# A change to a kernel

A Trainium2 kernel in raw Bass. Each change is traced through the code before it is run; then its result is given, and at the end why.

## The inputs

From the reference program:

~~~python
kernel_name = 'mk_gnn_preln_d4_gnn_r16_9e0f8b'
~~~

The reference program's inputs, by name, type and shape:

~~~text
x: float32 [6250, 96]
src: int32 [100000]
dst: int32 [100000]
L0_gnn_qW: float32 [96, 96]
L0_gnn_kW: float32 [96, 96]
L0_gnn_vW: float32 [96, 96]
L1_gnn_W: float32 [96, 96]
L1_gnn_b: float32 [96]
L3_gnn_W1: float32 [96, 96]
L3_gnn_b1: float32 [96]
L3_gnn_W2: float32 [96, 96]
L3_gnn_b2: float32 [96]
~~~

## The kernel

This version passes the check below. Parts that the changes do not touch are left out, as marked.

~~~python
from contextlib import ExitStack
import concourse.bass as bass
from concourse import mybir
ALU = mybir.AluOpType
ACT = mybir.ActivationFunctionType
AX = mybir.AxisListType
F32, F16, BF16, F8 = mybir.dt.float32, mybir.dt.float16, mybir.dt.bfloat16, mybir.dt.float8e4
I32, U16, U8 = mybir.dt.int32, mybir.dt.uint16, mybir.dt.uint8
P = 128
NODES, EDGES, D, HEADS = 6250, 100000, 96, 4
DH = D // HEADS
TILES = -(-NODES // P)
LAST = NODES - (TILES - 1) * P
GROUP = 2 * P
GROUPS = -(-NODES // GROUP)
# ... lines 16 to 18 left out
RUN = 36
TWOS_RUN = RUN // 2
EVEN = TILES // 4 * 4
NORMED = 4
CAP = P * RUN
SCAN = 125
COLS = EDGES // SCAN
STRIDE = 16
CHUNK = 5
CHUNKS = GROUPS // CHUNK
# ... lines 29 to 31 left out
EARLY = (CHUNKS - 1) * CHUNK
# ... lines 33 to 38 left out
BODIES = TILES // RING
# ... lines 40 to 48 left out
EPS_LN, EPS_ATT, EPS_MSG = 1e-5, 1e-8, 1e-7
STEPS, ALPHA, BETA = 10, 0.1, 0.9
THETA = BETA ** STEPS + ALPHA * sum(BETA ** i for i in range(STEPS))
class Sig:
    def __init__(self, k, name, start=0):
        self.sem = k.top.enter_context(k.nc.semaphore(name))
        self.base = start
# ... lines 56 to 58 left out
    def at(self, n):
        return self.base + n
class Again(Sig):
    def __init__(self, k, old, n):
        self.sem, self.base = old.sem, n
# ... lines 64 to 68 left out
    def at(self, X, e):
        return X * self.per + (e + 1 + self.base)
class Kernel:
    def __init__(self, nc, top):
        self.nc, self.top, self.sigs = nc, top, []
        self.v, self.a, self.pe, self.pool, self.sp = nc.vector, nc.scalar, nc.tensor, nc.gpsimd, nc.sync
    def sig(self, name, start=0):
        return Sig(self, name, start)
    def buf(self, ctx, name, shape, dt):
        return ctx.enter_context(self.nc.sbuf_tensor(name, shape, dt))
    def bank(self, ctx, name, dt=F32):
        return ctx.enter_context(self.nc.psum_tensor(name, [P, 2048 // mybir.dt.size(dt)], dt))
    def settle(self, eng):
        eng.sem_inc(self.spare.sem, 1)
# ... lines 83 to 88 left out
def tiles_of(b):
    return slice(b * RING, (b + 1) * RING)
def signals(k):
    k.spare = k.sig("spare")
# ... lines 93 to 101 stand in the diff
    k.bound_in = k.sig("bound_in")
    k.rows_t, k.rows_sb, k.kv_zero = (k.sig(x) for x in ("rows_t", "rows_sb", "kv_zero"))
    k.rows_out = [k.sig(f"rows_out{h}") for h in range(2)]
    k.prepared = k.sig("prepared")
    k.bt, k.val, k.counted, k.before, k.same, k.prod, k.ranked, k.rank, k.hot_r, k.placed, k.slots_out = (
        k.sig(x) for x in ("bt", "val", "counted", "before", "same", "prod", "ranked", "rank", "hot_r", "placed",
                           "slots_out"))
    k.codes, k.decoded, k.planes = k.sig("codes"), k.sig("decoded"), k.sig("planes")
    k.base1, k.full_s, k.full_ps, k.filled_s = (k.sig(x) for x in ("base1", "full_s", "full_ps", "filled_s"))
    attention_signals(k)
    k.most_s, k.most_ps, k.verdict = (k.sig(x) for x in ("most_s", "most_ps", "verdict"))
def constants_and_loads(k, x_in, dst_in, ws):
# ... lines 114 to 119 stand in the diff
        pool.iota(k.count1[:], [[1, P]], base=1, channel_multiplier=0,
                  allow_small_or_imprecise_dtypes=True).then_inc(k.const_raw.sem, 1)
        pool.wait_ge(k.const_raw.sem, k.const_raw.at(1))
        pool.affine_select(out=k.ident[:], in_=k.ident[:], compare_op=ALU.not_equal, fill=1.0, base=0,
                           pattern=[[-1, P]], channel_multiplier=1)
        pool.affine_select(out=k.tri[:], in_=k.ones[:], compare_op=ALU.is_gt, fill=0.0, base=0,
# ... lines 126 to 136 left out
    def scalar():
# ... lines 138 to 142 left out
        for b_, w, bias in zip(k.wl, (w1, w31, w32), (b1, b31, b32)):
            a.dma_start(b_[0:D, :], w).then_inc(k.params_in.sem, 16)
            a.dma_start(b_[D:D + 1, :], bias.rearrange("(a n) -> a n", a=1)).then_inc(k.params_in.sem, 16)
    gpsimd(), vector(), scalar(), sync()
def load_edges(k, src_in, dst_in):
    v, a, pe, pool, sp = k.v, k.a, k.pe, k.pool, k.sp
    with ExitStack() as ctx:
        below = k.buf(ctx, "below", [SCAN, GROUPS], F32)
# ... lines 151 to 166 stand in the diff
            some = k.dall[:].rearrange("p (e s) -> p e s", s=STRIDE)[:, :, 0]
            v.tensor_tensor(less[:], under(some, GROUPS), over(bound[:], COLS // STRIDE), ALU.is_lt).then_inc(k.below.sem, 1)
            v.wait_ge(k.below.sem, k.below.at(1))
            v.tensor_reduce(below[:], less[:], AX.X, ALU.add).then_inc(k.below.sem, 1)
            v.wait_ge(k.first_ps.sem, k.first_ps.at(1))
# ... lines 172 to 178 stand in the diff
                    norm.scale(turn - 2)
                if 1 <= turn <= NORMED:
                    norm.variance(turn - 1)
                if turn < NORMED:
                    norm.center(turn)
        def tensor():
            pe.wait_ge(k.consts.sem, k.consts.at(1))
# ... lines 186 to 192 stand in the diff
            for g in range(early):
                load(a, g, k.ed, dst_in)
            for turn in range(NORMED + 1):
                if turn >= 1:
                    norm.deviation(turn - 1)
                if turn < NORMED:
                    norm.square(turn)
                for g in range(early + a_turn * turn, min(early + a_turn * (turn + 1), GROUPS)):
                    load(a, g, k.ed, dst_in)
        def sync():
            sp.wait_ge(k.first.sem, k.first.at(2))
            for g in range(GROUPS):
# ... lines 205 to 216 stand in the diff
        self.mean, self.var, self.rstd = k.col
    def center(self, b):
        k, v, t = self.k, self.k.v, tiles_of(b)
        v.tensor_reduce(self.mean[:, t], k.X[:, t, :], AX.X, ALU.add).then_inc(k.ln_sum.sem, 1)
        v.wait_ge(k.ln_sum.sem, k.ln_sum.at(b + 1))
        v.tensor_scalar(self.mean[:, t], self.mean[:, t], 1.0 / D, None, ALU.mult).then_inc(k.ln_mean.sem, 1)
        v.wait_ge(k.ln_mean.sem, k.ln_mean.at(b + 1))
        v.tensor_tensor(k.H[:, t, :], k.X[:, t, :], over(self.mean[:, t], D), ALU.subtract).then_inc(k.ln_cen.sem, 1)
    def square(self, b):
        k, a, t = self.k, self.k.a, tiles_of(b)
        a.wait_ge(k.ln_cen.sem, k.ln_cen.at(b + 1))
        a.square(k.T[:, t, :], k.H[:, t, :]).then_inc(k.ln_sq.sem, 1)
    def variance(self, b):
# ... lines 230 to 241 stand in the diff
        v.reciprocal(self.rstd[:, t], self.rstd[:, t]).then_inc(k.ln_rstd.sem, 1)
        v.wait_ge(k.ln_rstd.sem, k.ln_rstd.at(b + 1))
        v.scalar_tensor_tensor(k.H[:, t, :], k.H[:, t, :], 0.0, over(self.rstd[:, t], D),
# ... lines 245 to 251 stand in the diff
    def __init__(self, k, spare):
        super().__init__(k)
        self.spare = spare
    def of(self, turn):
        b = NORMED + turn // self.STEPS
        return (b, turn % self.STEPS) if b < BODIES else (None, None)
    def columns(self, turn):
        k, v = self.k, self.k.v
        b, step = self.of(turn)
        if step == 1:
# ... lines 262 to 275 stand in the diff
        if step is None:
            return
        if step == 3:
            return self.deviation(b)
        tiles = range(RING * b, RING * b + RING)
        if step == 0:
            for t in tiles:
                x = a.activation(k.H[:, t, :], k.X[:, t, :], ACT.Copy, accum_out=self.mean[:, t:t + 1])
            x.then_inc(k.ln_sum.sem, 1)
        if step == 1:
            a.wait_ge(k.ln_mean.sem, k.ln_mean.at(b + 1))
            for t in tiles:
                x = a.activation(k.H[:, t, :], k.X[:, t, :], ACT.Identity, bias=self.mean[:, t:t + 1])
            x.then_inc(k.ln_cen.sem, 1)
        if step == 2:
# ... lines 291 to 297 stand in the diff
                x = a.activation(k.H[:, t, :], k.H[:, t, :], ACT.Relu, scale=self.rstd[:, t:t + 1])
# ... lines 299 to 305 stand in the diff
        for turn in range(BODIES + 2):
            if turn >= 2:
                norm.scale(turn - 2)
# ... lines 309 to 313 left out
        for turn in range(BODIES + 1):
# ... lines 315 to 320 left out
class Linear:
    def __init__(self, k, ctx, name, src, w, cols, bias, finish):
        self.k, self.src, self.w, self.cols, self.finish = k, src, w, cols, finish
        self.rows_in = D + 1 if bias else D
# ... lines 325 to 351 left out
    def outputs(self, i, eng):
        k = self.k
        for j in range(RING):
            t = RING * i + j
            eng.wait_ge(k.lin_mm.sem, k.lin_mm.at(t + 1))
# ... lines 357 to 361 left out
def linear(k, name, src, w, cols, bias, eng, finish):
    with ExitStack() as ctx:
        lin = Linear(k, ctx, name, src, w, cols, bias, finish)
# ... lines 365 to 370 left out
        def scalar_and_finish():
            for i in range(BODIES):
                lin.copies(i)
                if eng is k.a and i:
                    lin.outputs(i - 1, k.a)
            if eng is k.a:
# ... lines 377 to 381 left out
        if eng is k.v:
# ... lines 383 to 386 left out
class Folded:
# ... lines 388 to 425 left out
    def output(self, b, h):
        k, n = self.k, 2 * b + h
        j0, j1 = self.PARTS[h]
        eng, finish = self.finish[b // BODIES]
        eng.wait_ge(k.lin_mm.sem, k.lin_mm.at(n + 1))
# ... lines 431 to 444 left out
class Projection:
    PAIR = 2
    def __init__(self, k, ctx):
        self.k = k
        k.q2 = k.H[:].bitcast(F16)
# ... lines 450 to 455 left out
    def squares(self):
# ... lines 457 to 459 left out
        pe.matmul(self.turned[:, 0:3 * D], k.ones[0:D, :], self.w2[:], start=True, stop=True).then_inc(k.q_unit_ps.sem, 1)
    def roots(self):
# ... lines 462 to 468 left out
        a.sqrt(unit[:], unit[:]).then_inc(k.q_root.sem, 1)
    def units(self):
# ... lines 471 to 473 left out
        v.tensor_scalar(unit[:].bitcast(I32), unit[:].bitcast(I32), EXPONENT, None, ALU.bitwise_and).then_inc(k.q_unit.sem, 1)
# ... lines 475 to 490 left out
        pool.memset(k.kv[:, TILES:BTILES, :, :], 0.0).then_inc(k.kv_zero.sem, 1)
# ... lines 492 to 494 left out
    def transposes(self, g):
# ... lines 496 to 498 left out
        pe.wait_ge(k.ln_h.sem, k.ln_h.at(self.tiles(g)[-1] // RING + 1))
        for n, t in enumerate(self.tiles(g)):
            x = pe.transpose(self.turned[0:D, n * P:(n + 1) * P], k.H[:, t, :], k.ident[:])
# ... lines 502 to 521 left out
    def high(self, g):
        k, a = self.k, self.k.a
        a.wait_ge(k.lin_mm.sem, k.lin_mm.at(g + 1))
        a.wait_ge(k.x_plus.sem, k.x_plus.at(self.tiles(g)[-1] // RING + 1))
# ... lines 526 to 534 left out
    def end(self):
        k = self.k
        for e in (k.v, k.a, k.pe, k.pool, k.sp):
            e.wait_ge(k.q_lo.sem, k.q_lo.at(GROUPS))
            e.wait_ge(k.q_per.sem, k.q_per.at(5))
            e.wait_ge(k.kv_zero.sem, k.kv_zero.at(2))
        for s in (k.lin_tr, k.lin_copied, k.lin_mm):
            s.base += GROUPS
def load_slot_rows(k, tile, e):
    g0 = (e % CHUNKS) * CHUNK
    part, g0 = (0, g0) if g0 < EARLY else (1, g0 - EARLY)
# ... lines 546 to 548 left out
def bucket_edges(k, projection):
    v, a, pe, pool, sp = k.v, k.a, k.pe, k.pool, k.sp
    with ExitStack() as ctx:
        of_rows = k.rows[:].rearrange("p h c i e -> p (h c i e)")
        ti, valid, rel = (of_rows[:, 2 * i * GROUPS * RUN:2 * (i + 1) * GROUPS * RUN].bitcast(dt).rearrange(
            "p (g r) -> p g r", r=RUN) for i, dt in enumerate((I32, F32, F32)))
        base = k.buf(ctx, "base", [P, GROUPS], F32)
# ... lines 556 to 567 left out
        before = [k.buf(ctx, f"before{i}", [P, TILES, 2], BF16) for i in range(2)]
# ... lines 569 to 571 left out
        parts = ((0, EARLY), (EARLY, GROUPS))
        rows16 = [k.buf(ctx, f"rows16_{h}", [P, 2, BTILES, g1 - g0], F16) for h, (g0, g1) in enumerate(parts)]
        identh = k.buf(ctx, "identh", [P, P], F16)
        warm = k.buf(ctx, "warm", [P, 1], F32)
# ... lines 576 to 580 left out
        half_d, lower = (spare[:, (2 + i) * GROUPS * RUN:(3 + i) * GROUPS * RUN].bitcast(I32).rearrange(
# ... lines 582 to 590 left out
        norm = LateNorm(k, flat(k.ed[:])[:, 0:RING * D].bitcast(F32).rearrange("p (t d) -> p t d", d=D))
# ... lines 592 to 598 left out
        def vector():
            projection.squares()
            v.tensor_scalar(count0_2[:], over(k.count1[:], 2), 1.0, None, ALU.subtract)
# ... lines 602 to 607 stand in the diff
            v.tensor_scalar(half_d, k.ed[:], P, 8, ALU.bitwise_and, ALU.logical_shift_left)
            projection.roots()
            v.wait_ge(k.prepared.sem, k.prepared.at(1))
            v.tensor_scalar(valid, rel, float(GROUP - 1), None, ALU.is_le).then_inc(k.prepared.sem, 1)
# ... lines 612 to 619 left out
            v.scalar_tensor_tensor(lower, lower, float(FIRST_D * P), k.es[:], ALU.add, ALU.add).then_inc(k.prepared.sem, 1)
            v.wait_ge(k.prepared.sem, k.prepared.at(7))
            v.tensor_copy(tile_odd[:, :, 0:2 * RUN - 1], tile0[:, :, 1:2 * RUN]).then_inc(k.prepared.sem, 1)
            v.wait_ge(k.prepared.sem, k.prepared.at(8))
# ... lines 624 to 641 stand in the diff
            v.tensor_reduce(k.filled[:], pc[0:1, 0:2], AX.X, ALU.add).then_inc(k.filled_s.sem, 1)
        def decode(h):
            of = slice(*parts[h])
# ... lines 645 to 658 left out
        def planes(h):
            of = slice(*parts[h])
            bits = placed[:, :, of].bitcast(U16)
            v.wait_ge(k.decoded.sem, k.decoded.at(2 * h + 1))
            v.tensor_copy(k.slots[:, 0, :, of], rows16[h][:, 0, :, :]).then_inc(k.planes.sem, 1)
            v.tensor_scalar(k.slots[:, 2, :, of], second[:, :, of], 1.0, None, ALU.max).then_inc(k.planes.sem, 1)
            v.tensor_scalar(k.slots[:, 1, :, of], bits, 11, HIGH_D - 1, ALU.logical_shift_right,
                            ALU.bitwise_and).then_inc(k.planes.sem, 1)
            v.tensor_scalar(k.slots[:, 3, :, of], bits, 7, LOW_D - 1, ALU.logical_shift_right,
                            ALU.bitwise_and).then_inc(k.planes.sem, 1)
# ... lines 669 to 701 left out
                                count0_2[:].unsqueeze(1).to_broadcast([P, third // 2, P, 2]),
                                ranks[:, r0:r0 + third // 2, :, :], ALU.is_equal).then_inc(k.hot_r.sem, 1)
        def gpsimd():
# ... lines 705 to 712 stand in the diff
                    tensor_rank(turn - 1)
                if turn < GROUPS:
                    tensor_count(turn)
# ... lines 716 to 720 left out
                if turn > EARLY:
                    turn_early(turn - EARLY - 1)
# ... lines 723 to 727 left out
            pe.matmul(pc[0:1, 0:2], k.ones[:, 0:1], k.full[:], start=True, stop=True).then_inc(k.full_ps.sem, 1)
# ... lines 729 to 774 left out
        def scalar():
            for turn in range(GROUPS + 1):
# ... lines 777 to 782 left out
                if turn < GROUPS:
                    a.wait_ge(k.counted.sem, k.counted.at(turn + 1))
                    if turn >= 2:
# ... lines 786 to 791 stand in the diff
                    a.activation(placed[:, 0:TILES, g:g + 1], po[:, 0:TILES].unsqueeze(2), ACT.Copy).then_inc(k.slots_out.sem, 1)
                if turn < GROUPS:
                    projection.high(turn)
                i = turn - EARLY - 1
                if 0 <= 8 * i < n_early:
# ... lines 797 to 803 stand in the diff
            of = k.slot_rows[0:m, h * n_early + n0:h * n_early + n1, :].rearrange("p (x i) e -> p i x e", i=2)
            for i in range(2):
                sp.dma_start(to[i][0:m, n0 // 2:n1 // 2, :], of[:, i, :, :]).then_inc(k.rows_out[h].sem, 16)
# ... lines 807 to 818 left out
        for e in (v, a, pe, pool, k.sp):
            e.wait_ge(k.rows_out[0].sem, k.rows_out[0].at(64))
            e.wait_ge(k.planes.sem, k.planes.at(8))
            e.wait_ge(k.filled_s.sem, k.filled_s.at(1))
def attention_signals(k):
# ... lines 824 to 833 left out
    k.added, k.added2 = k.sig("added"), k.sig("added2")
    k.row_out, k.col_out = ([Beat(k, f"at_{x}{b}", n) for b in range(2)] for x, n in (("row_out", 16 * CHUNKS + 16), ("col_out", 16)))
    k.out_c = Beat(k, "at_out_c", 2 * UP)
    k.av_set = k.sig("av_set")
def attention_and_adjacency(k, ctx):
# ... lines 839 to 858 left out
    bits = rowsum[:].bitcast(I32)
# ... lines 860 to 895 left out
    def sync_step(X, c, first=False, chunks=CP):
# ... lines 897 to 967 left out
    def vector_step(X, c, first=False, chunks=CP):
# ... lines 969 to 1010 left out
    def gpsimd_step(X, c, first=False, chunks=CP):
# ... lines 1012 to 1065 left out
    def tensor_step(X, c, first=False, chunks=CP):
# ... lines 1067 to 1082 left out
    def exponent(X, e):
# ... lines 1084 to 1086 left out
        a.activation(wv[i][:, :, D:D + HEADS], sc[i][:].rearrange("p (g h) -> p g h", h=HEADS), ACT.Exp,
                     scale=k.score_unit[:]).then_inc(k.exped.sem, 1)
# ... lines 1089 to 1110 left out
    def scalar_step(X, c, first=False, chunks=CP):
# ... lines 1112 to 1124 left out
    def paired(eng, step, lag=LAG, meanwhile=None):
        for c in range(lag):
            step(0, c, first=True)
        with eng.Fori(0, PAIRS - 1) as X:
            for c in range(lag, CP):
                step(X, c)
            for c in range(lag):
                step(X + 1, c)
        for c in range(lag, last_chunks + lag + 1):
            step(PAIRS - 1, c, chunks=last_chunks)
            if meanwhile and c == last_chunks + 1:
                meanwhile()
    def vector():
# ... lines 1138 to 1147 left out
        v.tensor_scalar(k.filled[:], k.filled[:], float(EDGES), None, ALU.is_equal).then_inc(k.most_s.sem, 1)
# ... lines 1149 to 1159 left out
        norm.scale(0)
    def first_norm():
        t = tiles_of(0)
# ... lines 1163 to 1166 left out
    def gpsimd():
        paired(pool, gpsimd_step)
        pool.wait_ge(k.normed.sem, k.normed.at(PAIRS - 1, last_tiles - 1))
        for b in range(1, BODIES):
            t = tiles_of(b)
            pool.tensor_tensor(k.X[:, t, :], k.X[:, t, :], k.R[:, t, :], ALU.add).then_inc(k.added2.sem, 1)
    def scalar():
        paired(a, scalar_step, meanwhile=lambda: norm.square(0))
        norm.deviation(0)
        a.wait_ge(k.ln_h.sem, k.ln_h.at(1))
        a.activation(k.T[:, tiles_of(0), :], k.H[:, tiles_of(0), :], ACT.Exp).then_inc(k.exps.sem, 1)
    norm = Norm(k)
# ... lines 1179 to 1184 left out
def verdict(k):
    v, pe = k.v, k.pe
    with ExitStack() as ctx:
# ... lines 1188 to 1199 left out
        return k.nc.values_load(fits[0:1, 0:1], min_val=0, max_val=1)
def dense_signals(k):
    k.ring_in = [k.sig(f"ring{r}") for r in range(RING)]
    k.used, k.free, k.done = k.sig("used", RING - 1), k.sig("free", RING), k.sig("done", RING)
    k.w2_set, k.unit_root, k.shrunk = (k.sig(x) for x in ("w2_set", "unit_root", "shrunk"))
    k.u_set, k.exps, k.prods, k.hi, k.res, k.lo, k.hi2, k.res2, k.lo2 = (
        k.sig(x) for x in ("u_set", "exps", "prods", "hi", "res", "lo", "hi2", "res2", "lo2"))
    k.low, k.sums, k.den_ok, k.inv, k.msg = (k.sig(x) for x in ("low", "sums", "den_ok", "inv", "msg"))
    k.agg = k.sig("agg", 1)
    k.deg0, k.deg_sqrt, k.deg_rec, k.deg_end = (k.sig(x) for x in ("deg0", "deg_sqrt", "deg_rec", "deg_end"))
    k.begun, k.part = k.sig("begun"), k.sig("part")
    k.z_sum, k.uf, k.u_hi, k.u_res, k.u_ready = (k.sig(x) for x in ("z_sum", "uf", "u_hi", "u_res", "u_ready"))
    k.ended, k.scaled = k.sig("ended"), k.sig("scaled")
    k.unit, k.unit_ps, k.per_unit = (k.sig(x) for x in ("unit", "unit_ps", "per_unit"))
    k.x_out = k.sig("x_out")
def edge_signals(k):
    k.e_all, k.e_in, k.e_ix, k.e_row = (k.sig(x) for x in ("e_all", "e_in", "e_ix", "e_row"))
    k.e_rel, k.e_hot = k.sig("e_rel", 1), k.sig("e_hot", 1)
    k.e_sum, k.e_acc = k.sig("e_sum", 1), k.sig("e_acc", 1)
# ... lines 1219 to 1221 left out
class Blocks:
# ... lines 1223 to 1261 left out
    def sync(self, ended=None, early=0):
        n = len(self.U) * BODIES
        for i in range(n):
            self.loads(i, 0 if i else early)
# ... lines 1266 to 1278 left out
def softmax_dense(k, ps, bank, Y, Ua):
    v, a, pe = k.v, k.a, k.pe
    with ExitStack() as ctx:
# ... lines 1282 to 1287 left out
        norm = Norm(k)
# ... lines 1289 to 1293 left out
        def vector():
# ... lines 1295 to 1310 left out
            for i in range(BODIES):
                v.wait_ge(k.agg.sem, k.agg.at(i))
                tiles = tiles_of(i)
                for h, (j0, j1) in enumerate(Folded.PARTS):
# ... lines 1315 to 1322 left out
                    den, num, eps, inverse = (x[:, j0:j1] for x in (dn[:, :, 0, :], dn[:, :, 1, :], e[:], inv[:]))
# ... lines 1324 to 1332 left out
                    v.tensor_tensor(num, num, eps, ALU.add).then_inc(k.msg.sem, 1)
# ... lines 1334 to 1356 left out
        def remainders(b):
            t = tiles_of(b)
# ... lines 1359 to 1362 left out
        def scalar():
            for b in range(BODIES):
                t = tiles_of(b)
                if b:
                    a.wait_ge(k.ln_h.sem, k.ln_h.at(b + 1))
                    a.activation(k.T[:, t, :], k.H[:, t, :], ACT.Exp).then_inc(k.exps.sem, 1)
# ... lines 1369 to 1375 left out
                a.activation(U[:, t, D:2 * D], k.T[:, t, :], ACT.Copy, scale=LO)
                a.wait_ge(k.res2.sem, k.res2.at(b + 1))
                a.activation(U[:, t, 3 * D:4 * D], Y[:, t, :], ACT.Copy, scale=LO).then_inc(k.lo2.sem, 1)
# ... lines 1379 to 1383 left out
        def scalar_sums():
            for i in range(BODIES):
                for j in range(RING):
                    a.wait_ge(k.free.sem, k.free.at(RING * i + j + 1 - RING))
                    a.wait_ge(k.done.sem, k.done.at(RING * i + j + 1))
                    a.activation(lo[:, j, :, :], halves(ps[j])[:, :, 1, :], ACT.Copy, scale=1.0 / LO).then_inc(k.low.sem, 1)
                tiles = tiles_of(i)
                a.wait_ge(k.deg0.sem, k.deg0.at(i + 1))
                a.sqrt(k.rc[:, tiles], k.rc[:, tiles]).then_inc(k.deg_sqrt.sem, 1)
# ... lines 1393 to 1399 left out
                a.activation(Ua[:, tiles, D:2 * D], k.T[:, tiles, :], ACT.Copy, scale=LO).then_inc(k.u_ready.sem, RING)
# ... lines 1401 to 1434 left out
        scalar(), vector(), scalar_sums(), tensor(), blocks.sync(early=1), first_loads()
# ... lines 1436 to 1444 left out
def degree_columns(k, unit, rc_is_there=False):
    v, a = k.v, k.a
    columns = (k.g, k.dinv) if rc_is_there else (k.g, k.dinv, k.rc)
    def vector():
# ... lines 1449 to 1452 left out
        for n, t in enumerate(columns):
            v.wait_ge(k.deg_sqrt.sem, k.deg_sqrt.at(n + 1))
            v.reciprocal(t[:], t[:]).then_inc(k.deg_rec.sem, 1)
        v.wait_ge(k.deg_rec.sem, k.deg_rec.at(len(columns)))
# ... lines 1457 to 1462 left out
    def scalar():
        for n, t in enumerate(columns):
            a.wait_ge(k.deg0.sem, k.deg0.at(n + 1))
            a.sqrt(t[:], t[:]).then_inc(k.deg_sqrt.sem, 1)
# ... lines 1467 to 1469 left out
def relu_to_h(k):
    return lambda t, ps: k.a.activation(k.H[:, t, :], ps, ACT.Relu)
def relu_add_to_x(k):
    return lambda t, ps: k.v.scalar_tensor_tensor(k.X[:, t, :], ps, 0.0, k.X[:, t, :], ALU.max, ALU.add)
def begin(k, b):
    v, t = k.v, tiles_of(b)
    v.wait_ge(k.ln_h.sem, k.ln_h.at(b + 1))
    v.scalar_tensor_tensor(k.T[:, t, :], k.H[:, t, :], SCALE, over(k.rc[:, t], D), ALU.mult, ALU.mult).then_inc(k.begun.sem, 1)
    v.wait_ge(k.begun.sem, k.begun.at(b + 1))
    v.tensor_scalar(k.H[:, t, :], k.T[:, t, :], ALPHA, None, ALU.mult).then_inc(k.part.sem, 1)
def end_appnp(k, b):
    v, t = k.v, tiles_of(b)
    v.tensor_tensor(k.T[:, t, :], k.T[:, t, :], over(k.out[:, t], D), ALU.mult).then_inc(k.ended.sem, 1)
    v.wait_ge(k.ended.sem, k.ended.at(b + 1))
    v.tensor_tensor(k.X[:, t, :], k.X[:, t, :], k.T[:, t, :], ALU.add).then_inc(k.ln_x.sem, 1)
    v.wait_ge(k.ln_x.sem, k.ln_x.at(b + 1))
class Unit:
# ... lines 1487 to 1494 left out
    def sums(self):
        k, pe = self.k, self.k.pe
        pe.wait_ge(k.w2_set.sem, k.w2_set.at(1))
        pe.matmul(self.bank[:, 0:D], k.ones[0:D + 1, :], self.w2[:], start=True, stop=True).then_inc(k.unit_ps.sem, 1)
# ... lines 1499 to 1502 left out
    def root(self):
        k, a = self.k, self.k.a
        a.wait_ge(k.unit.sem, k.unit.at(1))
        a.sqrt(self.unit[:], self.unit[:]).then_inc(k.unit_root.sem, 1)
    def power(self):
        k, v, unit = self.k, self.k.v, self.unit
        v.wait_ge(k.unit_root.sem, k.unit_root.at(1))
        v.tensor_scalar(unit[:].bitcast(I32), unit[:].bitcast(I32), EXPONENT, None, ALU.bitwise_and).then_inc(k.unit.sem, 1)
# ... lines 1511 to 1514 left out
def appnp_and_convolutions(k, ctx, ps, bank, Ua, out):
# ... lines 1516 to 1523 left out
    norm = Norm(k)
    last = STEPS - 1
# ... lines 1526 to 1528 left out
            sp.wait_ge(k.done.sem, k.done.at(RING * n["at"] + r + 1 - RING))
            k.settle(sp)
            sp.dma_start(k.ring[r][:, 0:WIDE], k.t_d[RING * n["body"] + r, :, :]).then_inc(k.ring_in[r].sem, 16)
    def products(n):
        for r in range(RING):
            pe.wait_ge(k.free.sem, k.free.at(RING * n["at"] + r + 1 - RING))
            pe.wait_ge(k.ring_in[r].sem, k.ring_in[r].at(16 * n["at"] + 16))
            k.settle(pe)
            w = k.ring[r][:, 0:WIDE].bitcast(F8).rearrange("p (g e h) -> p g e h", e=P, h=2)
            for t in range(TILES):
                if r == 0 and t == TILES - RING:
                    pe.wait_ge(k.u_ready.sem, k.u_ready.at(TILES * n["step"] + TILES))
# ... lines 1541 to 1544 left out
    def rows(n):
        for j in range(RING):
# ... lines 1547 to 1552 left out
            v.scalar_tensor_tensor(uf[j][:], z[:, j, :], k.g[:, tile], flat(k.H[:, tile, :]), ALU.mult,
# ... lines 1554 to 1557 left out
    def copies(n):
        for j in range(RING):
# ... lines 1560 to 1563 left out
            a.activation(lo[:, j, :], ps[j][:, D:2 * D], ACT.Copy, scale=1.0 / LO).then_inc(k.low.sem, 1)
# ... lines 1565 to 1569 left out
            a.activation(flat(n["next"][:, tile, D:2 * D]), res[j][:], ACT.Copy, scale=LO).then_inc(k.u_ready.sem, 1)
    def numbers(eng):
        def bodies(step, U, Un, first=0):
            if eng is pe:
                pe.wait_ge(k.u_ready.sem, k.u_ready.at(TILES * step + TILES - RING))
                k.settle(pe)
            with eng.Fori(first, BODIES) as i:
                yield {"step": step, "body": i, "at": step * BODIES + i, "this": U, "next": Un}
        yield from bodies(0, Ua, Ub, 1 if eng in (pe, sp) else 0)
        with eng.Fori(0, last // 2) as s:
            yield from bodies(2 * s + 1, Ub, Ua)
            yield from bodies(2 * s + 2, Ua, Ub)
    def last_numbers():
        return [{"step": last, "body": b, "at": last * BODIES + b, "this": Ub} for b in range(BODIES)]
# ... lines 1584 to 1589 left out
    def last_rows():
        for n in last_numbers():
            b = n["body"]
            t = tiles_of(b)
            for j in range(RING):
# ... lines 1595 to 1598 left out
                v.scalar_tensor_tensor(k.T[:, RING * b + j, :], z[:, j, :], k.g[:, RING * b + j:RING * b + j + 1],
                                       k.H[:, RING * b + j, :], ALU.mult, ALU.add).then_inc(k.uf.sem, 1)
            v.wait_ge(k.uf.sem, k.uf.at(RING * n["at"] + RING))
# ... lines 1602 to 1604 left out
            norm.scale(b)
            v.wait_ge(k.ln_h.sem, k.ln_h.at(b + 1))
            v.scalar_tensor_tensor(UD[:, t, :], k.H[:, t, :], SCALE, over(k.dinv[:, t], D), ALU.mult,
# ... lines 1608 to 1616 left out
    def last_copies():
        for n in last_numbers():
            b = n["body"]
            t = tiles_of(b)
            for j in range(RING):
# ... lines 1622 to 1624 left out
                a.activation(lo[:, j, :], ps[j][:, D:2 * D], ACT.Copy, scale=1.0 / LO).then_inc(k.low.sem, 1)
# ... lines 1626 to 1630 left out
            a.activation(Ua[:, t, D:2 * D], k.T[:, t, :], ACT.Copy, scale=LO).then_inc(k.lo.sem, 1)
# ... lines 1632 to 1644 left out
    of_all = STEPS * BODIES
# ... lines 1646 to 1650 left out
    folded = Folded(k, bank, k.T, k.wl[1:3], k.agg, [
        (a, lambda t, sums: a.activation(k.H[:, t, :], sums, ACT.Relu)),
# ... lines 1653 to 1667 left out
    def vector():
        for i in range(both):
            b, t, second = i % BODIES, tiles_of(i % BODIES), i >= BODIES
# ... lines 1671 to 1688 left out
            else:
                v.wait_ge(k.lin_out.sem, k.lin_out.at(2 * i + 2))
                v.tensor_tensor(UD[:, t, :], k.H[:, t, :], over(k.dinv[:, t], D), ALU.mult).then_inc(k.scaled.sem, 1)
# ... lines 1692 to 1696 left out
    def scalar():
        for i in range(both):
            b, t = i % BODIES, tiles_of(i % BODIES)
            for j in range(RING):
                a.wait_ge(k.free.sem, k.free.at(RING * i + j + 1 - RING))
                a.wait_ge(k.done.sem, k.done.at(RING * i + j + 1))
                a.activation(lo[:, j, :], ps[j][:, D:2 * D], ACT.Copy, scale=1.0 / LO).then_inc(k.low.sem, 1)
# ... lines 1704 to 1707 left out
            if i < BODIES:
# ... lines 1709 to 1711 left out
                a.activation(Ub[:, t, D:2 * D], k.T[:, t, :], ACT.Copy, scale=LO).then_inc(k.lo2.sem, 1)
# ... lines 1713 to 1743 left out
class Edges:
    def __init__(self, k, ctx, src_in, dst_in):
        self.k = k
        self.src = k.buf(ctx, "e_src", [SCAN, COLS], I32)
        self.dst = k.buf(ctx, "e_dst", [SCAN, COLS], I32)
        self.ix = k.buf(ctx, "e_ixb", [SCAN, 2], I32)
# ... lines 1750 to 1777 left out
    def sum(self, loads, key, width, attend=False):
# ... lines 1779 to 1804 left out
        def vector():
            v.memset(self.acc[:, :, 0:width], 0.0).then_inc(k.e_zero.sem, 1)
            v.wait_ge(k.e_zero.sem, k.e_zero.at(1))
            with v.Fori(0, COLS) as e:
# ... lines 1809 to 1816 left out
                with v.Fori(0, TILES) as b:
# ... lines 1818 to 1822 left out
                    v.tensor_scalar(self.rel[:], self.rel[:], float(P), None, ALU.subtract).then_inc(k.e_rel.sem, 1)
# ... lines 1824 to 1828 left out
        def scalar():
            with a.Fori(0, COLS) as e:
                a.wait_ge(k.e_clip.sem, k.e_clip.at(e + 1))
                a.activation(self.msg[:, D:D + HEADS], self.sc[:], ACT.Exp).then_inc(k.e_exp.sem, 1)
# ... lines 1833 to 1848 left out
                       (k.e_acc, TILES)):
            s.base += per * COLS
        for e in (v, a, pe, pool, k.sp):
# ... lines 1852 to 1858 stand in the diff
    q_d = k.nc.dram_tensor("e_qkv", [TILES * P, 3 * D], F32).ap()
    v.memset(k.X[:, TILES - 1, :], 0.0).then_inc(k.x_zero.sem, 1)
# ... lines 1861 to 1867 left out
    v.wait_ge(k.ln_h.sem, k.ln_h.at(0))
    v.tensor_tensor(k.X[:], k.X[:], k.H[:], ALU.add).then_inc(k.x_plus.sem, 1)
    for e in (v, a, k.pe):
        e.wait_ge(k.x_plus.sem, k.x_plus.at(BODIES + 1))
    with ExitStack() as ctx:
        qkv = k.buf(ctx, "e_allb", [P, TILES, 3 * D], F32)
        linear(k, "e_qkv_lin", k.H, k.wq, 3 * D, False, a, lambda t, ps: a.activation(qkv[:, t, :], ps, ACT.Copy))
# ... lines 1875 to 1878 left out
    with ExitStack() as ctx:
        E = Edges(k, ctx, src_in, dst_in)
        wide = E.wide
        def step(ins, n=1):
# ... lines 1883 to 1887 left out
        step(v.tensor_scalar(den, E.acc[:, :, D:D + HEADS], EPS_ATT, None, ALU.add))
        step(v.reciprocal(den, den))
        for h in range(HEADS):
            step(v.tensor_tensor(k.T[:, :, h * DH:(h + 1) * DH], E.acc[:, :, h * DH:(h + 1) * DH],
                                 den[:, :, h:h + 1].to_broadcast([P, TILES, DH]), ALU.mult))
        v.tensor_copy(k.odeg[:, 0:TILES], E.acc[:, :, AV - 1])
        step(v.tensor_tensor(k.X[:], k.X[:], k.T, ALU.add))
        layernorm(k)
        a.wait_ge(k.ln_h.sem, k.ln_h.at(0))
        a.activation(wide[:, :, 0:D], k.H[:], ACT.Exp).then_inc(k.exps.sem, 1)
        k.exps.base += 1
        v.wait_ge(k.exps.sem, k.exps.at(0))
        v.tensor_tensor(wide[:, :, D:2 * D], k.H[:], wide[:, :, 0:D], ALU.mult)
# ... lines 1901 to 1906 left out
        step(v.tensor_scalar(m, den, 0.5, None, ALU.max))
        step(v.reciprocal(m, m))
        step(v.tensor_tensor(m, m, num, ALU.mult))
        step(v.tensor_tensor(m, m, e, ALU.add))
        v.tensor_tensor(k.T, m, k.H[:], ALU.add)
        step(v.tensor_copy(k.ideg[:], E.acc[:, :, 2 * D]))
# ... lines 1913 to 1923 left out
        for s in range(STEPS):
            E.publish(E.u_d, k.T)
            E.sum([(E.u_d, E.dst, E.msg[:, 0:D])], E.src, D)
            step(v.tensor_tensor(k.T, E.acc[:, :, 0:D], over(k.g[:], D), ALU.mult))
            v.tensor_tensor(k.T, k.T, k.H[:], ALU.add).then_inc(k.e_rows.sem, 1)
# ... lines 1929 to 1933 left out
        k.ln_x.base += BODIES
        layernorm(k)
        v.wait_ge(k.ln_h.sem, k.ln_h.at(0))
        for name, w, eng, finish in (("e_l3a", k.wl[1], a, relu_to_h), ("e_l3b", k.wl[2], v, relu_add_to_x)):
            v.tensor_tensor(k.T, k.H[:], over(k.dinv[:], D), ALU.mult).then_inc(k.e_rows.sem, 1)
            E.publish(E.u_d, k.T)
            E.sum([(E.u_d, E.src, E.msg[:, 0:D])], E.dst, D)
            step(v.tensor_tensor(k.T, k.T, E.acc[:, :, 0:D], ALU.add))
            step(v.tensor_tensor(k.T, k.T, over(k.dinv[:], D), ALU.mult))
            for x in (k.pe, a):
                x.wait_ge(k.e_rows.sem, k.e_rows.at(0))
            linear(k, name, k.T, w, D, True, eng, finish(k))
    store_x(k, out)
def gnn(nc, x_in, src_in, dst_in, qw, kw, vw, w1, b1, w31, b31, w32, b32, out):
    with ExitStack() as top:
        k = Kernel(nc, top)
# ... lines 1950 to 1953 left out
        k.rows_d = [nc.dram_tensor(f"slot_rows_d{h}", [-(-BTILES // TURN[h]) * TURN[h], n, 2, P], F16).ap()
                    for h, n in enumerate((EARLY, CHUNK))]
        k.c_d = nc.dram_tensor("adjacency", [BTILES, P, WIDE], U8).ap()
        k.t_d = nc.dram_tensor("adjacency_t", [BTILES, P, WIDE], U8).ap()
        k.X = k.buf(top, "X", [P, TILES, D], F32)
        k.H = k.buf(top, "H", [P, TILES, D], F32)
        k.R = k.buf(top, "T", [P, BTILES, D], F32)
        k.T = k.R[:, 0:TILES, :]
        k.ident = k.buf(top, "ident", [P, P], F32)
        k.identb = k.buf(top, "identb", [P, P], BF16)
        k.count1 = k.buf(top, "count1", [P, P], BF16)
        k.pid = k.buf(top, "pid", [P, 2], F32)
# ... lines 1966 to 1971 stand in the diff
        k.most = k.buf(top, "most_all", [P, 1], F32)
        k.full = k.buf(top, "full", [P, 2], F32)
        k.fits = k.buf(top, "fits", [1, 1], I32)
        k.filled = k.buf(top, "filled", [1, 1], F32)
        k.col = [k.buf(top, f"col{i}", [P, TILES], F32) for i in range(3)]
        k.aT = [k.buf(top, f"aT{i}", [P, RING * P], F32) for i in range(2)]
        k.wq = k.buf(top, "wq", [D, 3 * D], F32)
        k.wl = [k.buf(top, f"wl{i}", [D + 1, D], F32) for i in range(3)]
        with ExitStack() as ctx:
# ... lines 1981 to 1985 left out
            k.v_unit = k.buf(ctx, "v_unit", [P, 1], F32)
            k.bound = k.buf(ctx, "bound", [P, 2], F32)
# ... lines 1988 to 1993 stand in the diff
                for e in (v, a, pe, pool, sp):
                    e.wait_ge(k.params_in.sem, k.params_in.at(16 * 9))
# ... lines 1996 to 1999 left out
        k.rc, k.out, k.g, k.dinv, k.dinv_out = (
            k.buf(top, x, [P, TILES], F32) for x in ("col_rc", "col_out", "col_g", "col_dinv", "col_dinv_out"))
        before = [s.base for s in k.sigs]
        with nc.If(dense > 0):
            dense_layers(k, out)
        for s, base in zip(k.sigs, before):
# ... lines 2006 to 2026 left out
~~~

## The check

Each version is built for the chip and then run in the instruction-level simulator with its race detector on. The run must end, and the outputs must be finite and agree with the reference within bounds. A version can fail by a data race, a semaphore race, a deadlock, NaN or inf, wrong values, a read of memory that it has not written, or a refusal by the build. The simulator fills memory that was never written with NaN and refuses most reads of bytes that still belong to an earlier tile. The race detector takes semaphore waits and drains, with what follows from them, as order. Queue order serves between TensorE's matmuls and transposes, except in the row-tile case below; on another engine it does not order a compute instruction's write after an earlier compute instruction's read, whatever the distance. It also counts as data races, when nothing orders them, two engines on one PSUM bank and 32-partition quadrant, reads included; two matmuls from different row tiles of one tiling mode into one bank and quadrant; and two Pool instructions in which different Q7 cores both read or both write the same 16 partitions, the cores being counted from each operand's start partition. A wait on an engine's compute instruction covers its earlier compute instructions. Most reads of SBUF or PSUM bytes last written under another tensor's name are refused, padding included.

## Change 1, to the kernel above

~~~diff
--- before.py
+++ after.py
@@ -93,9 +93,8 @@
     k.const_raw, k.consts, k.ident_b = k.sig("const_raw"), k.sig("consts"), k.sig("ident_b")
     k.x_zero, k.dall_in, k.x_in, k.params_in = (k.sig(x) for x in ("x_zero", "dall_in", "x_in", "params_in"))
     k.below, k.first_ps, k.first, k.edges_in = (k.sig(x) for x in ("below", "first_ps", "first", "edges_in"))
-    k.ln_x, k.ln_sum, k.ln_mean, k.ln_cen, k.ln_sq, k.ln_var, k.ln_vare, k.ln_std, k.ln_rstd, k.ln_h = (
-        k.sig(x) for x in ("ln_x", "ln_sum", "ln_mean", "ln_cen", "ln_sq", "ln_var", "ln_vare", "ln_std", "ln_rstd",
-                           "ln_h"))
+    k.ln_x, k.ln_sum, k.ln_mean, k.ln_cen, k.ln_sq, k.ln_var, k.ln_std, k.ln_rstd, k.ln_h = (
+        k.sig(x) for x in ("ln_x", "ln_sum", "ln_mean", "ln_cen", "ln_sq", "ln_var", "ln_std", "ln_rstd", "ln_h"))
     k.lin_tr, k.lin_copied, k.lin_mm, k.lin_out = (k.sig(x) for x in ("lin_tr", "lin_copied", "lin_mm", "lin_out"))
     k.x_plus, k.q_unit, k.q_unit_ps, k.q_root, k.q_scaled, k.q_per, k.q_hi, k.q_lo = (
         k.sig(x) for x in ("x_plus", "q_unit", "q_unit_ps", "q_root", "q_scaled", "q_per", "q_hi", "q_lo"))
@@ -114,6 +113,7 @@
     v, a, pool, sp = k.v, k.a, k.pool, k.sp
     def gpsimd():
         pool.memset(k.ones[:], 1.0)
+        pool.memset(k.eps[:], EPS_LN)
         pool.memset(k.ident[:], 0.0)
         pool.iota(k.pid[:], [[P, 2]], base=1, channel_multiplier=1, allow_small_or_imprecise_dtypes=True)
         pool.iota(k.dpid[:], [[P, 2]], base=FIRST_D, channel_multiplier=1, allow_small_or_imprecise_dtypes=True)
@@ -151,16 +151,17 @@
         bound = k.buf(ctx, "below_bound", [SCAN, GROUPS], F32)
         less = k.buf(ctx, "less", [SCAN, GROUPS, COLS // STRIDE], BF16)
         first_f = k.buf(ctx, "first_fb", [1, GROUPS], F32)
-        first = k.buf(ctx, "first", [1, GROUPS], I32)
         pc = k.bank(ctx, "pc")
         norm = Norm(k)
-        early = 4
-        a_turn = 5
+        early = 5
+        a_turn = 4
         def gpsimd():
             pool.iota(bound[:], [[GROUP, GROUPS]], base=0, channel_multiplier=0,
                       allow_small_or_imprecise_dtypes=True).then_inc(k.bound_in.sem, 1)
             for b in range(NORMED):
-                add_h(k, b)
+                pool.wait_ge(k.ln_h.sem, k.ln_h.at(b + 1))
+                t = tiles_of(b)
+                pool.tensor_tensor(k.X[:, t, :], k.X[:, t, :], k.H[:, t, :], ALU.add).then_inc(k.x_plus.sem, 1)
         def vector():
             v.wait_ge(k.dall_in.sem, k.dall_in.at(16))
             v.wait_ge(k.bound_in.sem, k.bound_in.at(1))
@@ -172,7 +173,7 @@
             v.tensor_scalar(first_f[:], pc[0:1, 0:GROUPS], float(STRIDE), float(EDGES - CAP + STRIDE), ALU.mult,
                             ALU.min).then_inc(k.first.sem, 1)
             v.wait_ge(k.first.sem, k.first.at(1))
-            v.tensor_scalar(first[:], first_f[:], -float(STRIDE), 0.0, ALU.add, ALU.max).then_inc(k.first.sem, 1)
+            v.tensor_scalar(k.first_edge[:], first_f[:], -float(STRIDE), 0.0, ALU.add, ALU.max).then_inc(k.first.sem, 1)
             v.wait_ge(k.x_in.sem, k.x_in.at(32))
             for turn in range(NORMED + 2):
                 if turn >= 2:
@@ -186,7 +187,7 @@
             pe.wait_ge(k.below.sem, k.below.at(2))
             pe.matmul(pc[0:1, 0:GROUPS], k.ones[0:SCAN, 0:1], below[:], start=True, stop=True).then_inc(k.first_ps.sem, 1)
         def load(eng, g, buf_, arr):
-            at = eng.value_load(first[0:1, g:g + 1], min_val=0, max_val=EDGES - CAP)
+            at = eng.value_load(k.first_edge[0:1, g:g + 1], min_val=0, max_val=EDGES - CAP)
             eng.dma_start(buf_[:, g, :], arr[bass.ds(at, CAP)].rearrange("(p r) -> p r", p=P)).then_inc(k.edges_in.sem, 16)
         def scalar():
             a.wait_ge(k.first.sem, k.first.at(2))
@@ -205,12 +206,7 @@
                 load(sp, g, k.es, src_in)
         gpsimd(), vector(), tensor(), scalar(), sync()
         for e in (v, a, pe, pool, sp):
-            e.wait_ge(k.edges_in.sem, k.edges_in.at(32 * GROUPS))
             e.wait_ge(k.ln_h.sem, k.ln_h.at(NORMED))
-def add_h(k, b):
-    k.pool.wait_ge(k.ln_h.sem, k.ln_h.at(b + 1))
-    t = tiles_of(b)
-    k.pool.tensor_tensor(k.X[:, t, :], k.X[:, t, :], k.H[:, t, :], ALU.add).then_inc(k.x_plus.sem, 1)
 class Norm:
     def __init__(self, k):
         self.k = k
@@ -230,12 +226,10 @@
         k, v, t = self.k, self.k.v, tiles_of(b)
         v.wait_ge(k.ln_sq.sem, k.ln_sq.at(b + 1))
         v.tensor_reduce(self.var[:, t], k.T[:, t, :], AX.X, ALU.add).then_inc(k.ln_var.sem, 1)
-        v.wait_ge(k.ln_var.sem, k.ln_var.at(b + 1))
-        v.tensor_scalar(self.var[:, t], self.var[:, t], 1.0 / D, EPS_LN, ALU.mult, ALU.add).then_inc(k.ln_vare.sem, 1)
     def deviation(self, b):
         k, a, t = self.k, self.k.a, tiles_of(b)
-        a.wait_ge(k.ln_vare.sem, k.ln_vare.at(b + 1))
-        a.sqrt(self.rstd[:, t], self.var[:, t]).then_inc(k.ln_std.sem, 1)
+        a.wait_ge(k.ln_var.sem, k.ln_var.at(b + 1))
+        a.activation(self.rstd[:, t], self.var[:, t], ACT.Sqrt, bias=k.eps[:], scale=1.0 / D).then_inc(k.ln_std.sem, 1)
     def scale(self, b):
         k, v, t = self.k, self.k.v, tiles_of(b)
         v.wait_ge(k.ln_std.sem, k.ln_std.at(b + 1))
@@ -245,7 +239,7 @@
                                ALU.max, ALU.mult).then_inc(k.ln_h.sem, 1)
     def end(self):
         k = self.k
-        for s in (k.ln_sum, k.ln_mean, k.ln_cen, k.ln_sq, k.ln_var, k.ln_vare, k.ln_std, k.ln_rstd, k.ln_h):
+        for s in (k.ln_sum, k.ln_mean, k.ln_cen, k.ln_sq, k.ln_var, k.ln_std, k.ln_rstd, k.ln_h):
             s.base += BODIES
 class LateNorm(Norm):
     STEPS = 5
@@ -262,14 +256,15 @@
             t = tiles_of(b)
             v.wait_ge(k.ln_sum.sem, k.ln_sum.at(b + 1))
             v.tensor_scalar(self.mean[:, t], self.mean[:, t], -1.0 / D, None, ALU.mult).then_inc(k.ln_mean.sem, 1)
-        if step == 3:
-            t = tiles_of(b)
-            v.wait_ge(k.ln_sq.sem, k.ln_sq.at(b + 1))
-            v.tensor_scalar(self.var[:, t], self.var[:, t], 1.0 / D, EPS_LN, ALU.mult, ALU.add).then_inc(k.ln_vare.sem, 1)
         if step == 4:
             t = tiles_of(b)
             v.wait_ge(k.ln_std.sem, k.ln_std.at(b + 1))
             v.reciprocal(self.rstd[:, t], self.rstd[:, t]).then_inc(k.ln_rstd.sem, 1)
+        if turn % self.STEPS == 0 and NORMED <= NORMED + turn // self.STEPS - 1 < BODIES:
+            b = NORMED + turn // self.STEPS - 1
+            t = tiles_of(b)
+            v.wait_ge(k.ln_h.sem, k.ln_h.at(b + 1))
+            v.tensor_tensor(k.X[:, t, :], k.X[:, t, :], k.H[:, t, :], ALU.add).then_inc(k.x_plus.sem, 1)
     def rows(self, turn):
         k, a = self.k, self.k.a
         b, step = self.of(turn)
@@ -291,7 +286,7 @@
             a.wait_ge(k.ln_cen.sem, k.ln_cen.at(b + 1))
             for t in tiles:
                 x = a.activation(self.spare[:, t % RING, :], k.H[:, t, :], ACT.Square, accum_out=self.var[:, t:t + 1])
-            x.then_inc(k.ln_sq.sem, 1)
+            x.then_inc(k.ln_var.sem, 1)
         if step == 4:
             a.wait_ge(k.ln_rstd.sem, k.ln_rstd.at(b + 1))
             for t in tiles:
@@ -299,7 +294,7 @@
             x.then_inc(k.ln_h.sem, 1)
     def end(self):
         super().end()
-        self.k.ln_var.base -= BODIES - NORMED
+        self.k.ln_sq.base -= BODIES - NORMED
 def layernorm(k):
     norm = Norm(k)
     def vector():
@@ -602,6 +597,7 @@
             v.tensor_copy(number_2[:], over(k.count1[:, 0:TILES], 2))
             v.tensor_copy(identh[:], k.ident[:])
             v.memset(placed[:, TILES:BTILES, :], 0.0)
+            v.wait_ge(k.edges_in.sem, k.edges_in.at(32 * GROUPS))
             v.wait_ge(k.base1.sem, k.base1.at(2))
             v.tensor_tensor(rel, k.ed[:], over(base[:], RUN), ALU.subtract).then_inc(k.prepared.sem, 1)
             v.tensor_scalar(ti, k.es[:], 7, None, ALU.logical_shift_right).then_inc(k.prepared.sem, 1)
@@ -624,18 +620,18 @@
             v.tensor_tensor(code[:], lower, half_d, ALU.add).then_inc(k.prepared.sem, 1)
             v.wait_ge(k.prepared.sem, k.prepared.at(10))
             for turn in range(GROUPS + 1):
-                norm.columns(turn)
                 if turn:
                     vector_before(turn - 1)
+                norm.columns(turn)
                 if turn < GROUPS:
                     vector_count(turn)
                 if turn:
                     projection.low(turn - 1)
+                    if turn == GROUPS:
+                        planes(0)
                     vector_place(turn - 1)
                 if turn == EARLY + 1:
                     decode(0)
-                if turn == EARLY + 2:
-                    planes(0)
             decode(1)
             planes(1)
             v.wait_ge(k.full_ps.sem, k.full_ps.at(1))
@@ -705,8 +701,6 @@
             pool.iota(base[:], [[GROUP, GROUPS]], base=0, channel_multiplier=0,
                       allow_small_or_imprecise_dtypes=True).then_inc(k.base1.sem, 1)
             pool.memset(tile0, 0.0).then_inc(k.base1.sem, 1)
-            for b in range(NORMED, BODIES):
-                add_h(k, b)
         def tensor():
             for turn in range(GROUPS + 1):
                 if turn:
@@ -786,6 +780,8 @@
                         a.wait_ge(k.prod.sem, k.prod.at(2 * (turn - 2) + 1))
                     a.activation(before[turn % 2][:], over(pp[turn % 2][:, 0:TILES], 2), ACT.Copy).then_inc(k.before.sem, 1)
                     projection.copy(turn)
+                if turn == EARLY:
+                    a.activation(warm[:], k.ones[:, 0:1], ACT.Exp).then_inc(k.kv_zero.sem, 1)
                     norm.rows(turn)
                 if turn:
                     a.wait_ge(k.placed.sem, k.placed.at(g + 1))
@@ -797,7 +793,6 @@
                     n1 = min(8 * i + 8, n_early)
                     copy_rows(0, 8 * i, n1, EARLY * min(TURN[0], BTILES - 4 * i * TURN[0]))
             copy_rows(1, 0, 4, CHUNK * TURN[1])
-            a.activation(warm[:], k.ones[:, 0:1], ACT.Exp).then_inc(k.kv_zero.sem, 1)
         def spread(h, n0, n1):
             to = k.rows_d[h].rearrange("(x t) g i e -> i (t g) x e", t=TURN[h])
             m = min(TURN[h], BTILES - n0 // 2 * TURN[h]) * (parts[h][1] - parts[h][0])
@@ -1852,7 +1847,7 @@
             e.wait_ge(k.e_acc.sem, k.e_acc.at(0))
 def general_layers(k, x_in, src_in, dst_in, out):
     v, a, sp = k.v, k.a, k.sp
-    for s in (k.ln_sum, k.ln_mean, k.ln_cen, k.ln_sq, k.ln_var, k.ln_vare, k.ln_std, k.ln_rstd, k.ln_h):
+    for s in (k.ln_sum, k.ln_mean, k.ln_cen, k.ln_sq, k.ln_var, k.ln_std, k.ln_rstd, k.ln_h):
         s.base += 1
     for e in (v, sp):
         e.wait_ge(k.added2.sem, k.added2.at(BODIES - 1))
@@ -1966,6 +1961,7 @@
         k.dpid = k.buf(top, "dpid", [P, 2], F32)
         k.tri = k.buf(top, "tri", [P, P], BF16)
         k.ones = k.buf(top, "ones", [P, P], F32)
+        k.eps = k.buf(top, "eps", [P, 1], F32)
         k.odeg = k.buf(top, "odeg", [P, BTILES], F32)
         k.ideg = k.buf(top, "ideg", [P, TILES], F32)
         k.ring = [k.buf(top, "ring_0", [P, SLOT], U8)]
@@ -1988,6 +1984,7 @@
             with ExitStack() as c2:
                 k.es = k.buf(c2, "es", [P, GROUPS, RUN], I32)
                 k.ed = k.buf(c2, "ed", [P, GROUPS, RUN], I32)
+                k.first_edge = k.buf(c2, "first", [1, GROUPS], I32)
                 k.dall = k.buf(c2, "dall", [SCAN, COLS], I32)
                 constants_and_loads(k, x_in, dst_in, (qw, kw, vw, w1, b1, w31, b31, w32, b32))
                 load_edges(k, src_in, dst_in)
~~~

### Trace

1. Hunks in order.
- Signals: `ln_vare` removed.
- Constants: Pool memset of `k.eps`.
- `load_edges`: local `first` becomes `k.first_edge`; `early`/`a_turn` become 5/4; `add_h` is inlined on Pool; the all-engine wait on `edges_in` goes.
- `Norm`: `variance` loses its scaling; `deviation` uses Sqrt with bias `k.eps[:]` and scale 1/D; `end` loses `ln_vare`.
- `LateNorm`: `columns` loses step 3 and gains the X += H add; step 2 of `rows` increments `ln_var`; `end` corrects `ln_sq`.
- `bucket_edges` vector: waits for `edges_in`; `columns` moves behind `vector_before`; `planes(0)` moves to turn GROUPS.
- `bucket_edges` Pool: late adds removed.
- `bucket_edges` scalar: the warm Exp moves in front of `norm.rows(turn)`, under a new `if`.
- `general_layers`: list without `ln_vare`.
- Buffers: `k.eps` [P,1] F32 and `k.first_edge` [1,25] I32.

2. `k.eps`: who writes it before the first read? `pool.memset(k.eps[:], EPS_LN)` stands ahead of the later Pool iota that increments `bound_in`. Vector waits for `bound_in.at(1)`, and a wait on a Pool compute instruction covers its earlier compute instructions. Scalar's `deviation` waits for `ln_var`, which Vector increments after that. The write is therefore ordered before the read, under the same name. The bias is a [P,1] F32 operand, which the Trainium skill's ScalarE page allows as a per-partition pointer, with `func(scale * in + bias)`: sqrt(sum/96 + 1e-5), the former value.

3. First norm loop, NORMED = 4. Turn 0: `center(0)`, then scalar `square(0)`. Turn 1: `variance(0)` waits for `ln_sq` 1 and increments `ln_var` to 1; scalar `deviation(0)` waits for `ln_var` 1. Turn 2: `scale(0)` waits for `ln_std` 1. The last turn, 5, scales body 3. Counts reach 4 for `ln_sum`, `ln_mean`, `ln_cen`, `ln_sq`, `ln_var`, `ln_std`, `ln_h`. No cycle here.

4. Loads: GROUPS = ceil(6250/256) = 25. Scalar loads groups 0 to 4, then 4 per turn over 5 turns: 5 + 20 = 25, all covered. Sync loads 25 as well. That gives 50 DMAs times 16 = 800 = 32 * 25, which the new vector wait demands. `k.first_edge` is written by Vector before `first` reaches 2, and scalar and sync wait for 2 before `value_load`. It sits in `c2`, beside `es` and `ed`, so it outlives `load_edges`, where the loads may still be queued.

5. Removed `edges_in` wait: does Vector read `k.ed` or `k.es` before its new wait? The printed reads, `rel`, `ti`, `half_d` and the later `lower`, follow the wait. Omitted lines of other engines are not visible; nothing printed on Pool reads them before.

6. Adds: Pool increments `x_plus` for bodies 0 to 3, Vector from body 4. Could Vector's increment stand in for Pool's? Vector waits for `base1.at(2)`, whose Pool instructions come after the four adds, so the fourth Pool increment is covered first. No mixing there.

7. Late schedule constants: CHUNKS = 25 // 5 = 5 and EARLY = (5 - 1) * 5 = 20. TILES = 49. RING's definition is left out. The loops run over `tiles_of(b)` for BODIES = TILES // RING and `k.X` holds exactly TILES tiles, so RING divides 49, and 7 with BODIES = 7 is the value that fits NORMED = 4 < BODIES.

8. Scalar hunk. After the change the text reads:
`if turn < GROUPS:` ... `projection.copy(turn)`
`if turn == EARLY:`
`    a.activation(warm[:], ...)...`
`    norm.rows(turn)`.
The context line `norm.rows(turn)` keeps its 20-space indentation, the same as the new `a.activation`. The new `if` has 16 spaces, so it closes `if turn < GROUPS`. Which turns still call `rows`? Only turn 20. Formerly it was every turn from 0 to 24.

9. What does `rows(20)` emit? `of(20)`: b = 4 + 20 // 5 = 8, step 0. With BODIES = 7, 8 is not below 7, so `of` gives (None, None) and `rows` returns at `if step is None`. Even were BODIES larger, only body 8's step 0 would be issued. Thus steps 0 to 4 of bodies 4, 5 and 6 never appear on scalar.

10. Vector side by hand. Turn 0: `vector_before` is skipped; `columns(0)`: b = 4, step 0; the step 1 and step 4 tests fail, and the new add tests `4 <= 4 + 0 - 1`, false. `vector_count(0)` runs. Turn 1: `vector_before(0)`, then `columns(1)`: b = 4, step 1, so `v.wait_ge(k.ln_sum.sem, k.ln_sum.at(b + 1))`, that is 5.

11. Can `ln_sum` reach 5? Its incrementers so far: `center` for bodies 0 to 3, four counts, in `load_edges`. The fifth was to come from `x.then_inc(k.ln_sum.sem, 1)` in `rows` at turn 0, which is now never issued. No Pool, sync or TensorE line printed increments it; later norms stand behind `bucket_edges` on Vector or wait on its results. The semaphore remains at 4 and Vector waits for ever in turn 1. The other engines then starve: scalar at `counted.at(turn + 1)`, since Vector never passes turn 1 to count, and TensorE behind that.

12. Remaining places. `kv_zero` still gets 2 (memset and warm). `ln_sq` increments: 4, and `end` adds BODIES - (BODIES - 4) = 4, consistent; `ln_var` would need BODIES, which the intended `rows` supplied. `planes(0)` at turn 24's successor, 25, follows `decode(0)` at 21. A use of `ln_vare` in omitted lines cannot be ruled out, but the printed uses are all gone. Space grows by about 100 bytes of row plus 4, small.

13. Weighing: the dropped `rows` calls are certain on every schedule and block Vector at turn 1, with `ln_sum` at 4 against a wanted 5. No earlier race or unwritten read was found in the printed lines. The forecast is a hang in the bucketing phase.

Verdict before the run: it deadlocks (chance of passing: 2 in 100).

### Result

The version deadlocked.

~~~text
DeadlockException: Deadlock detected!
simulate(): machine quiescent with 53 timeline(s) still parked — deadlock:
  core 0 I-1607: parked on SemWait { wait: SyncWait { sync_type: semaphore, id: 140, ant_name: Some("bt"), wait_mode: sem_ge_imm, wait_value: Some(2), wait_reg: None }, receive_overhead_ns: 29 }
~~~

## Trying a fix

Steps 8 to 11 found this fault: with `norm.rows(turn)` caught under `if turn == EARLY:`, `ln_sum` stays at 4 against 5. The printed timeline, I-1607, waits for `bt` at 2 (semaphore 140), likely a follower starved by Vector. A repair must restore `rows` to every turn below GROUPS.

~~~diff
--- before.py
+++ after.py
@@ -781,7 +781,7 @@
                     a.activation(before[turn % 2][:], over(pp[turn % 2][:, 0:TILES], 2), ACT.Copy).then_inc(k.before.sem, 1)
                     projection.copy(turn)
+                    norm.rows(turn)
                 if turn == EARLY:
                     a.activation(warm[:], k.ones[:, 0:1], ACT.Exp).then_inc(k.kv_zero.sem, 1)
-                    norm.rows(turn)
                 if turn:
                     a.wait_ge(k.placed.sem, k.placed.at(g + 1))
~~~

`rows` now runs in turns 0 to 24, so bodies 4 to 6 supply `ln_sum`, `ln_var` and `ln_h`. Vector's adds in turns 5, 10 and 15 bring `x_plus` to 7. The warm Exp still runs once, and `kv_zero` reaches 2. The remaining risk is a left-out reader of the edge buffers or of `kv_zero`, or a hazard from the moved `planes(0)`. The printed counts close, so passing is likely. Chance of passing: 84 in 100.

The patched version passed the check.

The run confirms that with `rows` called again the bucketing phase finishes; the version was not run on a chip. The patch cures the fault, adds no order, and gives up nothing of the change. "A repair must restore `rows` to every turn below GROUPS" asks too much: with seven bodies, turns 15 to 24 return at once. The seven bodies and the `bt` reading rest on left-out lines.

## Why change 1 failed

The rule comes from the code: a wait for at least a count passes only if enough increments are issued. Before the change, `norm.rows(turn)` stood under `if turn < GROUPS:`, so Scalar issued steps 0, 2 and 3 of each late body, whose results Vector's `columns` waits for, one turn before the wait. The Trainium skill's page on hangs lists unsatisfiable semaphore waits as a cause, so a chip would hang too (not run).

The trace in hindsight. Step 8 decided it, reading the indentation; steps 9 to 11 carried it to the count. Recounted: 5 + 4 * 5 = 25 loads per engine, 50 * 16 = 800, EARLY = 20, body 8 at turn 20.

Step 7 inferred seven bodies with RING unprinted, and its reason is too strong: RING = 1 also divides 49 and leaves NORMED = 4 below BODIES. The forecast does not rest on it, since step 9 shows that turn 20 could issue at most body 8's step 0. Step 11's list of starved engines rests on left-out lines; the message shows a `bt` wait, consistent with it but not named in it. The pass of the patched version settles the open doubts of steps 5 and 12 for this check: no early read of the edges and no leftover `ln_vare` failed it. The `k.eps` bias, the late adds and the moved `planes(0)` passed together with the rest; no run tested them alone.

To carry over. When a diff inserts an `if` above an unchanged line, check by indentation which condition now governs that line, then count whether its semaphore increments still reach the values that other engines wait for.
